# A change to a kernel

A Trainium2 kernel in raw Bass. Each change is traced through the code before it is run; then its result is given, and at the end why.

## The inputs

From the reference program:

~~~python
kernel_name = 'mk_hybrid_d2_jaxref_r8_0c78fb'
~~~

The reference program's inputs, by name, type and shape:

~~~text
L0_attn_a_x: float32 [4, 512, 128]
L0_attn_a_Wq: float32 [4, 128, 128]
L0_attn_a_Wk: float32 [4, 128, 128]
L0_attn_a_Wv: float32 [4, 128, 128]
L0_attn_a_Wo: float32 [4, 128, 128]
L0_attn_a_bo: float32 [4, 128]
L0_attn_a_ln1_g: float32 [4, 128]
L0_attn_a_ln1_b: float32 [4, 128]
L0_attn_a_W1: float32 [4, 128, 512]
L0_attn_a_b1: float32 [4, 512]
L0_attn_a_W2: float32 [4, 512, 128]
L0_attn_a_b2: float32 [4, 128]
L0_attn_a_ln2_g: float32 [4, 128]
L0_attn_a_ln2_b: float32 [4, 128]
L0_attn_b_w_attn: float32 [128, 384]
L0_attn_b_w_proj: float32 [128, 128]
L0_attn_b_embk: float32 [128, 8]
L0_attn_b_embv: float32 [128, 8]
L0_ffn_Wg: float32 [128, 8]
L0_ffn_bg: float32 [8]
L0_ffn_We: float32 [8, 128, 128]
L0_ffn_be: float32 [8, 128]
L1_attn_a_Wq: float32 [128, 128]
L1_attn_a_bq: float32 [128]
L1_attn_a_Wk: float32 [128, 128]
L1_attn_a_bk: float32 [128]
L1_attn_a_Wv: float32 [128, 128]
L1_attn_a_bv: float32 [128]
L1_attn_a_Wo: float32 [128, 128]
L1_attn_a_bo: float32 [128]
L1_attn_a_rel_k_emb: float32 [257, 8]
L1_attn_a_rel_v_emb: float32 [257, 8]
L1_attn_b_Wq: float32 [128, 128]
L1_attn_b_bq: float32 [128]
L1_attn_b_Wk: float32 [128, 128]
L1_attn_b_bk: float32 [128]
L1_attn_b_Wv: float32 [128, 128]
L1_attn_b_bv: float32 [128]
L1_attn_b_k_kernel: float32 [128, 256]
L1_attn_b_k_D: float32 [128]
L1_attn_b_ssm_kernel: float32 [128, 256]
L1_attn_b_D: float32 [128]
L1_attn_b_Wo: float32 [128, 128]
L1_attn_b_bo: float32 [128]
L1_ffn_wqkv: float32 [2, 128, 1536]
L1_ffn_q_scale: float32 [2, 64]
L1_ffn_k_scale: float32 [2, 64]
L1_ffn_wo: float32 [2, 512, 128]
L1_ffn_ln_g: float32 [2, 128]
L1_ffn_ln_b: float32 [2, 128]
L1_ffn_w1: float32 [2, 128, 682]
L1_ffn_b1: float32 [2, 682]
L1_ffn_w2: float32 [2, 341, 128]
L1_ffn_b2: float32 [2, 128]
~~~

## The kernel

This version passes the check below. Parts that the changes do not touch are left out, as marked.

~~~python
from contextlib import ExitStack
import concourse.bass as bass
from concourse import mybir
F32 = mybir.dt.float32
F32R = mybir.dt.float32r
ALU = mybir.AluOpType
ACT = mybir.ActivationFunctionType
AX = mybir.AxisListType
P = 128
C = 4
T = 512
NT = T // P
BANKS = 8
NEG = -1.0e30
EPS = 1e-5
DEPTH_A, DH_A, LOC, BUCKET = 4, 16, 4, 64
NB_A = T // BUCKET
HID_A = 4 * P
HEADS_R, D_R, QG = 16, 8, 8
GROUPS = T // QG
TILES = C * GROUPS
CHUNKS = TILES // 4
BATCH = 16
BATCHES = TILES // BATCH
SCORES, TURN, EMBED, CHOSEN = 6, 8, 10, 12
FOLDS, VALUES = ((24, 26), (18, 26)), 24
STEPS = TILES + BATCH + 2
assert STEPS % 2 == 0
ET_W = 2 * T - QG
EV_LO, EV_W = 2 * P, 3 * P
SEG, NEAR_W = 3 * P + QG, 6 * P + QG
EXPERTS = 8
DEPTH_W, HEADS_W, D_W, WIN = 2, 8, 64, 64
PAIRS = HEADS_W // 2
HID_W, HT_W = 341, 3
TAPS, DFT = 256, 384
FT = DFT // P
def columns(parts):
    at, out = 0, {}
    for name, width in parts:
        out[name] = (at, width)
        at += width
    return out, at
CONST, CONST_W = columns([
    ("ident", 128), ("mean", 128), ("ones", 128), ("pair_ones", 128), ("own_query", 128), ("fold", 128),
    ("zeros", 64), ("spread_mask", 16), ("repeat", 192), ("causal_query", 128), ("causal_rows", 248), ("diag_query", 128), ("local_mask", 256),
    ("swap_mask", 64), ("window_mask", 192), ("linear_mask", 64), ("lower", 64), ("eps", 4)])
EXACT_W = sum(CONST[name][1] for name in ("repeat", "causal_query", "causal_rows"))
WORK_W, LOW = 23328, 16168
WA, WA_W = columns([
    ("q_loc", 128), ("k_loc", 128), ("qkv", 256), ("o", 128), ("w1", HID_A), ("w2", HID_A),
    ("bo", 1), ("g1", 1), ("b1n", 1), ("b1", 4), ("b2", 1), ("g2", 1), ("b2n", 1)])
WE, WE_W = columns([("experts", EXPERTS * P), ("gate", EXPERTS), ("be", P), ("bg", EXPERTS)])
WR, WR_W = columns([("q", 128), ("k", 128), ("v", 128), ("o", 128), ("bq", 1), ("bk", 1), ("bv", 1), ("bo", 1)])
WW, WW_W = columns([
    ("q", 512), ("k", 512), ("v", 512), ("o", 512),
    ("w1a", HT_W * P), ("w1g", HT_W * P), ("w2", HT_W * P),
    ("qs", 1), ("ks", 1), ("g", 1), ("b", 1), ("b1a", HT_W), ("b1g", HT_W), ("b2", 1)])
WH, WH_W = columns([("q", 128), ("k", 128), ("v", 128), ("o", 128), ("kernels", 2 * TAPS),
                    ("bq", 1), ("bk", 1), ("bv", 1), ("bo", 1), ("k_D", 1), ("D", 1)])
SLOT = max(WA_W, WE_W, WR_W, WW_W, WH_W)
LOADS = ["A0", "A1", "A2", "A3", "E", "R0", "E", "R1", "W0", "W1", "H", "W0", "W1"]
class Step:
    def __init__(self, kind, n, k, load, stream, norm, updated, shift, affine, rotations, c=0, w=0, i=0, half=0, which=0, conv=0,
                 x="", pt=0, hp=0, src="", via="", dst="", gain=None, table=None, name="", u=0, tile=None):
        self.kind, self.n, self.k = kind, n, k
        self.load, self.stream, self.norm, self.shift = load, stream, norm, shift
        self.updated = updated
        self.affine, self.rotations = affine, rotations
        self.c, self.w, self.i = c, w, i
        self.half, self.which, self.conv = half, which, conv
        self.x, self.pt, self.hp = x, pt, hp
        self.src, self.via, self.dst = src, via, dst
        self.gain, self.table, self.name = gain, table, name
        self.u, self.tile = u, tile
STREAM = (("stream_done", 1, 1),)
def each(name, per, n=None):
    return tuple((name, per, i + 1) for i in range(n or per))
LAST_READ = {
    "enter": STREAM,
    "norm_mean": (("norm_centered", 1, 1),),
    "norm_scale": (("norm_rstd", 1, 1),),
    "a_project": (("a_local_copied", LOC + 1, LOC), ("a_local_copied", LOC + 1, LOC + 1)) + each("a_token_copied", 2),
    "a_context": (("a_q_turned", 1, 1), ("a_context_read", 1, 1)),
    "a_scores": each("a_scored", LOC),
    "a_turn": (("a_turned_act", 1, 1), ("a_turned_dve", 1, 1)),
    "a_values": (("a_normalised", 1, 1),),
    "a_out": (("a_heads", 1, 1),) + STREAM,
    "a_mlp": each("a_gelu", 4) + STREAM,
    "gate": (("gate_copied", 1, 1),),
    "gate_turn": each("gate_turned", C),
    "expert": tuple(("expert_scaled", 16, 2 * (4 * e + 3) + a + 1) for a in range(2) for e in range(2)),
    "expert_out": STREAM,
    "r_project": (("r_q_copied", 1, 1), ("r_keys_split", 1, 1), ("r_values_copied", 1, 1)),
    "r_out": STREAM,
    "w_rotate": (("w_sin", 1, 1),),
    "w_length": (("w_inverse", 1, 1),),
    "w_value": (("w_v_copied", 1, 1),),
    "w_scores": (("w_scored", 4, 3), ("w_scored", 4, 4)),
    "w_turn": (("w_turned_act", 1, 1), ("w_turned_dve", 1, 1)),
    "w_values": (("w_heads_copied", 1, 1),),
    "w_out": STREAM,
    "w_mlp": tuple((x, HT_W, j + 1) for j in range(HT_W) for x in ("w_gelu", "w_gated")) + STREAM,
    "h_kernels": (("h_taps", 1, 1),) + each("h_spectra", 4),
    "h_project": each("h_projected", 3),
    "h_turn": (("h_turned", 1, 1),),
    "h_forward": each("h_transformed", 2),
    "h_inverse": (("h_convolved", 1, 1),),
    "h_out": STREAM,
    "leave": (("token_out_done", 1, 1),)}
HELD = (6, 7)
SHORT = (0, 1, 2, 3, 4, 5)
def make_plan():
    plan, seen, released = [], {}, []
    banks, before, newest = [], [], [-1] * BANKS
    state = {"tile": 0, "stream": 0, "load": -1, "pool": range(BANKS)}
    lane_norm, lane_shift, lane_stream = [-1] * C, [-1] * C, [0] * C
    def add(kind, load=None, **more):
        n = seen.get(kind, 0)
        seen[kind] = n + 1
        lane = more.get("c", 0)
        if kind == "norm_mean":
            lane_norm[lane] += 1
        if kind == "shift":
            lane_shift[lane] += 1
        step = Step(kind, n, state["tile"], load=state["load"] if load is None else load, stream=state["stream"],
                    norm=lane_norm[lane], updated=tuple(lane_stream),
                    shift=lane_shift[lane], affine=seen.get("affine", 0),
                    rotations=seen.get("w_add", 0), **more)
        if kind == "norm_scale" and more["gain"]:
            seen["affine"] = seen.get("affine", 0) + 1
        if kind == "core":
            step.tile = tuple(newest)
        for name, a, b in LAST_READ.get(kind, ()):
            b_ = min(HELD if kind == "w_values" else state["pool"], key=lambda one: (newest[one], one))
            banks.append(b_)
            before.append(newest[b_])
            newest[b_] = len(released)
            released.append((name, state["stream"] + 1 if name == "stream_done" else a * n + b))
        state["tile"] += len(LAST_READ.get(kind, ()))
        if kind in ("enter", "a_out", "a_mlp", "expert_out", "r_out", "w_out", "w_mlp", "h_out", "fold"):
            state["stream"] += 1
            lane_stream[lane] = state["stream"]
        plan.append(step)
        return step
    def weights():
        state["load"] += 1
        add("weights", name=LOADS[state["load"]])
    def norm(**how):
        for c in range(C):
            add("norm_mean", c=c, **how)
        for c in range(C):
            add("norm_scale", c=c, **how)
    def stage_a():
        first = dict(src="inner", via="norm", dst="normed", gain=("g1", "b1n"), table=WA)
        second = dict(src="inner", via="stream", dst="normed", gain=("g2", "b2n"), table=WA)
        weights()
        norm(**first)
        for layer in range(DEPTH_A):
            load = state["load"]
            for i in range(C * NT + 3):
                c, w = divmod(i, NT)
                if i == 0:
                    add("a_project", c=0)
                if i < C * NT:
                    add("a_scores", c=c, w=w, i=i)
                if i == 0:
                    add("a_linear", c=0)
                if w == 3 and c + 1 < C:
                    add("a_linear", c=c + 1)
                if 1 <= i <= C * NT:
                    add("a_turn", c=(i - 1) // NT, w=(i - 1) % NT, i=i - 1)
                if 2 <= i <= C * NT + 1:
                    add("a_values", c=(i - 2) // NT, w=(i - 2) % NT, i=i - 2)
                if w == 1 and c < C:
                    add("a_context", c=c)
                if w == 2 and c + 1 < C:
                    add("a_project", c=c + 1)
                if w == 2 and 1 <= c:
                    add("a_out", c=c - 1)
                if layer and i == 0:
                    add("norm_scale", c=2, **first)
                    add("norm_mean", c=3, **first)
                if layer and i == 1:
                    add("norm_scale", c=3, **first)
                if w == 3 and 1 <= c:
                    add("norm_mean", c=c - 1, **second)
                if w == 0 and 2 <= c:
                    add("norm_scale", c=c - 2, **second)
            add("norm_mean", c=3, **second)
            add("a_mlp", c=0)
            add("norm_scale", c=3, **second)
            add("a_mlp", c=1)
            if layer < DEPTH_A - 1:
                weights()
                if layer == 0:
                    add("tables", which=0)
                first["via"] = "stream"
                add("norm_mean", c=0, **first)
                add("a_mlp", c=2, load=load)
                add("norm_scale", c=0, **first)
                add("norm_mean", c=1, **first)
                add("a_mlp", c=3, load=load)
                add("norm_scale", c=1, **first)
                add("norm_mean", c=2, **first)
            else:
                add("a_mlp", c=2)
                add("a_mlp", c=3)
        for c in range(C):
            add("fold", c=c)
    def stage_e():
        weights()
        norm(src="outer", via="stream", dst="normed", gain=None, table=None)
        add("gate")
        if seen["gate"] == 2:
            add("tables", which=1)
        for c in range(C):
            for half in range(2):
                add("expert", c=c, half=half)
                if c == 0 and half == 0:
                    add("gate_turn")
            add("expert_out", c=c)
    def stage_r(which):
        weights()
        norm(src="outer", via="stream", dst="normed", gain=None, table=None)
        for c in range(C):
            add("r_project", c=c, which=which)
        add("core", which=which)
        for c in range(C):
            add("r_out", c=c, which=which)
    def stage_w():
        of_shifted = dict(src="shifted", via="shift", dst="normed", gain=("g", "b"), table=WW)
        weights()
        if seen.get("shift", 0) == 0:
            add("tables", which=2)
        for c in range(C):
            add("shift", c=c, via="norm")
        for layer in range(DEPTH_W):
            load = state["load"]
            state["pool"] = SHORT
            items = [(c, x, pt) for c in range(C) for pt in range(PAIRS) for x in ("q", "k")]
            slot, newest_in = [], {}
            for r, (c, x, pt) in enumerate(items):
                slot.append(next(one for one in ((c - 1) % C, c) if not slot or one != slot[-1]))
            def rotate(r):
                c, x, pt = items[r]
                add("w_rotate", c=c, x=x, pt=pt, which=slot[r])
            def length(r):
                c, x, pt = items[r]
                add("w_length", c=c, x=x, pt=pt, which=slot[r], i=r - newest_in.get(slot[r], r - C))
                newest_in[slot[r]] = r
            def scale(r):
                c, x, pt = items[r]
                add("w_scale", c=c, x=x, pt=pt, which=slot[r])
            def added(r):
                c, x, pt = items[r]
                add("w_add", c=c, x=x, pt=pt, which=slot[r])
            lane_items, lane_pairs = 2 * PAIRS, PAIRS * NT // 2
            for j in range(lane_items + 3):
                if j >= 3:
                    scale(j - 3)
                if j < lane_items:
                    rotate(j)
                    added(j)
                if 1 <= j <= lane_items:
                    length(j - 1)
                if j == lane_items:
                    for a in range(NT):
                        add("w_value", c=0, i=a)
            pairs = [(c, i, hp) for c in range(C) for hp in range(PAIRS) for i in range(0, NT, 2)]
            first, held = seen.get("w_scores", 0), None
# ... lines 272 to 280 stand in the diff
                    lane, i, hp = pairs[j]
                    add("w_scores", c=lane, i=i, hp=hp)
                if r < C * lane_items:
                    rotate(r)
                if j < len(pairs):
                    add("w_exps", c=lane, i=i, hp=hp)
                if 1 <= j <= len(pairs):
                    lane, i, hp = pairs[j - 1]
                    add("w_turn", c=lane, i=i, hp=hp)
                if r < C * lane_items:
# ... lines 291 to 296 stand in the diff
                    lane, i, hp = pairs[j - 2]
                    if i == 0:
                        held = add("w_values", c=lane, i=i, hp=hp, u=first + j - 2)
                    else:
                        add("w_values_on", c=lane, i=i, hp=hp, u=first + j - 2, tile=held)
                        add("w_heads", c=lane, hp=hp, tile=held)
                if c and at == 2:
                    add("w_out", c=c - 1)
                if 0 < c < C and at == 2:
                    add("shift", c=c - 1, via="stream")
                if 0 < c < C and at == 4:
                    add("norm_mean", c=c - 1, **of_shifted)
                if 0 < c < C and at == 6:
                    add("norm_scale", c=c - 1, **of_shifted)
            state["pool"] = range(BANKS)
            add("shift", c=3, via="stream")
            add("w_mlp", c=0)
            add("norm_mean", c=3, **of_shifted)
            add("w_mlp", c=1)
            add("norm_scale", c=3, **of_shifted)
            if layer < DEPTH_W - 1:
                weights()
                add("shift", c=0, via="stream")
                add("w_mlp", c=2, load=load)
                add("shift", c=1, via="stream")
                add("w_mlp", c=3, load=load)
                add("shift", c=2, via="stream")
                add("shift", c=3, via="stream")
            else:
                add("w_mlp", c=2)
                add("w_mlp", c=3)
        for c in range(C):
            add("fold", c=c)
    def stage_h():
        weights()
        add("h_kernels")
        norm(src="outer", via="stream", dst="normed", gain=None, table=None)
        for c in range(C):
            add("h_project", c=c)
        for conv in range(2):
            for c in range(C):
                add("h_turn", c=c, conv=conv)
                add("h_forward", c=c, conv=conv)
                if c:
                    add("h_inverse", c=c - 1, conv=conv)
            add("h_inverse", c=C - 1, conv=conv)
        for c in range(C):
            add("h_out", c=c)
    for c in range(C):
        add("enter", c=c)
    norm(src="outer", via="stream", dst="inner", gain=None, table=None)
    stage_a()
    stage_e()
    stage_r(0)
    stage_e()
    stage_r(1)
    norm(src="outer", via="stream", dst="inner", gain=None, table=None)
    stage_w()
    stage_h()
    norm(src="outer", via="stream", dst="inner", gain=None, table=None)
    stage_w()
    for c in range(C):
        add("leave", c=c)
    return plan, released, banks, before
class Tile:
    def __init__(self, which, G):
        self.which, self.G, self.g = which, G, G % BATCH
        self.at = which * TILES + G
        self.batch = G // BATCH
        self.lane, self.block = divmod(self.batch, NT)
        self.group = BATCH * self.block + self.g
        self.nk = NT if which else self.block + 1
        self.slot = G // QG % 3
        self.cols = slice(QG * (G % QG), QG * (G % QG + 1))
def halves_of(batch):
    first, second = 2 * batch % 3, (2 * batch + 1) % 3
    return (0, 64) if first < second else (64, 0)
def hybrid_network(nc, ins, scratch, out):
    plan, released, bank_of, tile_before = make_plan()
    ctx = ExitStack()
    with ctx:
# ... lines 378 to 462 left out
        at = WR_W + 2048 + T
# ... lines 464 to 497 left out
        def wt(step, table_, name, lo=0, width=None):
            a, w = table_[name]
            s = slots[step.load % 2]
# ... lines 501 to 511 left out
        def source_ready(eng, s, c):
            if s.via == "shift":
                eng.wait_ge(sem("shift_done"), C * s.shift + c + 1)
            elif s.via == "norm":
                eng.wait_ge(sem("norm_done"), C * (s.norm - (s.kind == "norm_mean")) + c + 1)
            else:
                eng.wait_ge(sem("stream_done"), s.updated[c])
        def reached(eng, name, count):
            if not isinstance(count, int) or count > 0:
                eng.wait_ge(sem(name), count)
# ... lines 522 to 534 left out
        def weights_here(eng, s):
            eng.wait_ge(sem(f"slot{s.load % 2}_loaded"), 16 * (s.load // 2 + 1))
        @block.sync
        def _(sp):
            stage_ends = {}
            for s in plan:
                if s.load >= 0 and s.kind not in ("weights", "tables"):
                    stage_ends[s.load] = s.stream + (s.kind in ("fold", "a_mlp", "expert_out", "r_out", "w_mlp", "h_out"))
            def tables(s):
                if s.which < 2:
# ... lines 545 to 575 left out
                    for j in range(2 * QG):
                        shift = QG - 1 - j % QG
                        sp.dma_start(key_table[D_R * j:D_R * j + D_R, 0:wide], ET8[0:D_R, shift:shift + wide])\
# ... lines 579 to 595 left out
            def weights(s):
                if s.load >= 2:
                    sp.wait_ge(sem("stream_done"), stage_ends[s.load - 2])
                src = ins["w" + s.name]
                sp.dma_start(slots[s.load % 2][:, 0:src.shape[1]], src).then_inc(sem(f"slot{s.load % 2}_loaded"), 16)
# ... lines 601 to 614 left out
            order = [s for s in plan if s.kind == "enter"] + [s for s in plan if s.kind == "weights"][:2]
            loads = {s.load: s for s in plan if s.kind == "weights"}
            for s in plan:
                if s.kind == "w_rotate" and s.load + 1 in loads and loads[s.load + 1] not in order:
                    order.append(loads[s.load + 1])
                if s.kind in ("weights", "tables", "leave", "w_rotate") and s not in order:
                    order.append(s)
            for s in order:
                {"tables": tables, "weights": weights, "enter": enter, "leave": leave, "w_rotate": w_rotate}[s.kind](s)
            sp.wait_ge(sem("out_written"), 16 * C)
        @block.tensor
        def _(pe):
# ... lines 627 to 639 left out
            def leave(s):
                pe.wait_ge(sem("stream_done"), s.stream - C + s.c + 1)
# ... lines 642 to 651 left out
            def a_project(s):
                pe.wait_ge(sem("norm_done"), C * s.norm + s.c + 1)
# ... lines 654 to 722 left out
            def a_mlp(s):
                pe.wait_ge(sem("norm_done"), C * s.norm + s.c + 1)
# ... lines 725 to 731 left out
            def gate(s):
                o = take(s.k)
                for c in range(C):
                    pe.wait_ge(sem("norm_done"), C * s.norm + c + 1)
# ... lines 736 to 760 left out
            def r_project(s):
                pe.wait_ge(sem("norm_done"), C * s.norm + s.c + 1)
# ... lines 763 to 769 left out
            def core(s):
# ... lines 771 to 782 left out
                def spread(t):
                    if t.g % 4 == 0:
                        Q = t.at // 4
                        pe.wait_ge(sem("r_spread"), 2 * Q + 2)
                        if s.which:
                            pe.wait_ge(sem("r_keys_spread"), 2 * (Q - CHUNKS) + 2)
                            reached(pe, "r_position_copied", 4 * folds_before(1, t.G + SCORES - 2))
# ... lines 790 to 804 left out
                def scores(t):
                    Q, o = t.at // 4, bank[t.G % 2]
                    reached(pe, "r_exp", t.at - 1)
                    mine = slice((t.g % 4) * P, (t.g % 4 + 1) * P)
                    for half, keys_ in ((0, KR_HI), (0, KR_LO), (1, KR_HI)):
                        mm(o[:, 0:t.nk * P], A4[:, half, Q % 2, mine], keys_[:, t.lane, 0:t.nk * P],
# ... lines 811 to 820 left out
                def turn(t):
                    pe.wait_ge(sem("r_normal"), t.at + 1)
                    reached(pe, "r_turn_copied", t.at - 1)
# ... lines 824 to 827 left out
                def embedded(t):
                    pe.wait_ge(sem("r_turn_copied"), t.at + 1)
                    reached(pe, "r_chosen", t.at - 1)
# ... lines 831 to 846 left out
                def values(T_):
# ... lines 848 to 850 left out
                    lane, block = divmod(k, NT)
# ... lines 852 to 855 left out
                    if part == 0:
                        pe.wait_ge(sem("r_values_spread"), 4 * (C * s.which + lane) + 4)
                        reached(pe, "r_head_copied", BATCHES * s.which + k)
# ... lines 859 to 864 left out
                def fold(T_):
                    for half, lag in enumerate(FOLDS[s.which]):
# ... lines 867 to 877 left out
                        else:
                            pe.wait_ge(sem("r_diagonal"), min(CHUNKS * 2, CHUNKS + (T_ - 4) // 4 + 1))
                            reached(pe, "r_position_copied", 4 * folds_before(s.which, T_))
# ... lines 881 to 902 left out
            def w_rotate(s):
                pe.wait_ge(sem("shift_done"), C * s.shift + s.c + 1)
# ... lines 905 to 910 left out
            def w_scores(s):
                pe.wait_ge(sem("w_scaled"), 8 * (s.n // 8) + 2 * s.hp + 2)
                banks = [take(s.k + a) for a in range(2)]
                for u in range(2):
                    i = s.i + u
                    lo = 0 if i else WIN
                    for a in range(2):
                        rows_ = slice(D_W * a, D_W * a + D_W)
                        last = mm(banks[a][:, 256 * u + WIN + lo:256 * u + 256], QW[rows_, s.hp, i * P:(i + 1) * P],
                                  KW[rows_, s.hp, i * P - WIN + lo:(i + 1) * P])
                        if u:
                            last.then_inc(tile_full, 1)
            def w_turn(s):
                pe.wait_ge(sem("w_weighed"), s.n + 1)
# ... lines 925 to 931 left out
            def head_values(s, o):
                pe.wait_ge(sem("w_turned_act"), s.u + 1)
                pe.wait_ge(sem("w_turned_dve"), s.u + 1)
                for u in range(2):
                    i = s.i + u
                    for blk in range(0 if i else 1, 2):
                        for a in range(2):
                            h = 2 * s.hp + a
# ... lines 940 to 943 left out
            def w_values(s):
                if s.hp == 0:
# ... lines 946 to 955 left out
            def w_mlp(s):
                pe.wait_ge(sem("norm_done"), C * s.norm + s.c + 1)
# ... lines 958 to 981 left out
            def h_project(s):
                pe.wait_ge(sem("norm_done"), C * s.norm + s.c + 1)
                for j, x in enumerate("kvq"):
                    mm(take(s.k + j)[:, :], wt(s, WH, x), normed[:, s.c, :]).then_inc(tile_full, 1)
            def h_turn(s):
                if s.conv == 0:
# ... lines 988 to 1021 left out
            for s in plan:
                if s.kind in parts:
                    parts[s.kind](s)
        @block.scalar
        def _(act):
# ... lines 1027 to 1109 left out
            def w_rotate(s):
                if s.c == 0 and s.pt == 0 and s.x == "q":
                    act.wait_ge(sem("norm_done"), C * (s.norm + 1))
                full(s.k)
                act.activation(SQW[:, s.which, :], tile_of(s.k)[:, :], ACT.Square).then_inc(sem("w_squared"), 1)
            def w_length(s):
# ... lines 1116 to 1119 left out
                reached(act, "w_scaled", s.n - s.i + 1)
# ... lines 1121 to 1139 left out
            def w_heads(s):
                act.wait_ge(sem("w_valued"), s.n + 1)
                copy(AW[:, s.hp, :], tile_of(s.tile.k)[:, :]).then_inc(sem("w_heads_copied"), 1)
# ... lines 1143 to 1168 left out
            for s in plan:
                if s.kind in parts:
                    parts[s.kind](s)
        @block.vector
        def _(dve):
# ... lines 1174 to 1215 left out
            def add_residual(s, k, stream, bias=None):
                o = full(k)[:, :]
                if bias is None:
                    step = dve.tensor_tensor(stream[:, s.c, :], o, stream[:, s.c, :], ALU.add)
                else:
                    step = dve.scalar_tensor_tensor(out=stream[:, s.c, :], in0=o, scalar=bias, in1=stream[:, s.c, :],
                                                    op0=ALU.add, op1=ALU.add)
                step.then_inc(sem("stream_done"), 1)
            def fold(s):
                dve.wait_ge(sem("stream_done"), s.stream)
# ... lines 1226 to 1364 left out
            def core(s):
# ... lines 1366 to 1371 left out
                def chosen(t):
                    half = t.G // QG % 2
                    dve.wait_ge(sem("r_embedded"), t.at + 1)
                    if t.G % QG == 0:
                        reached(dve, "r_folded", 2 * BATCHES * s.which + 2 * (t.batch - 1) + half + 1 if t.batch else 0)
# ... lines 1377 to 1391 left out
                def position_copy(T_):
                    for half, lag in enumerate(FOLDS[s.which]):
# ... lines 1394 to 1397 left out
                        lane, block = divmod(k, NT)
                        to = block * P + 64 * half
                        rows_ = slice(32 * lane, 32 * lane + 32)
# ... lines 1401 to 1409 left out
                def head_copy(T_):
# ... lines 1411 to 1416 left out
                    lane, block = divmod(k, NT)
                    places = [(0, 0, P)] if halves_of(k)[0] == 0 else [(0, 64, 64), (64, 0, 64)]
                    for to, src, n in places:
                        dst, o = centered[:, lane, block * P + to:block * P + to + n], bank[7][:, src:src + n]
# ... lines 1421 to 1438 left out
                add_residual(s, s.k, outer, wt(s, WR, "bo") if s.which else None)
            def w_rotate(s):
                t = 0 if s.x == "q" else 2
                if s.n == 0:
                    dve.wait_ge(sem("rotary_loaded"), 16)
                reached(dve, "w_scaled", s.n - 2)
                dve.wait_ge(sem("w_squared"), s.n + 1)
                dve.scalar_tensor_tensor(out=R1[:, s.n % 3, :], in0=full(s.k)[:, :], scalar=wt(s, WW, s.x + "s"),
                                         in1=rotary[:, t, :], op0=ALU.mult, op1=ALU.mult).then_inc(sem("w_cos"), 1)
                dve.scalar_tensor_tensor(out=RS[:, s.n % 3, :], in0=full(s.k)[:, :], scalar=wt(s, WW, s.x + "s"),
                                         in1=rotary[:, t + 1, :], op0=ALU.mult, op1=ALU.mult).then_inc(sem("w_sin"), 1)
            def w_scale(s):
                dve.wait_ge(sem("w_added"), s.n + 1)
                dve.wait_ge(sem("w_inverse"), s.n + 1)
                dve.scalar_tensor_tensor(out=(QW if s.x == "q" else KW)[:, s.pt, :], in0=RNW[:, s.which, :], scalar=1e12,
                                         in1=R1[:, s.n % 3, :], op0=ALU.min, op1=ALU.mult).then_inc(sem("w_scaled"), 1)
            def w_scores(s):
                small = small_w[:, s.n % 4]
                banks = [full(s.k + a) for a in range(2)]
                for u in range(2):
                    lo = 64 if s.i + u else P
                    for a in range(2):
                        one = 2 * u + a
                        dve.tensor_tensor_reduce(out=PW[:, s.n % 3, one, lo:256], in0=banks[a][:, 256 * u + lo:256 * u + 256],
                                                 in1=k_("window_mask")[:, lo - 64:192], scale=-8.0, scalar=3e38,
                                                 op0=ALU.add, op1=ALU.min, accum_out=small[:, one:one + 1])\
                            .then_inc(sem("w_scored"), 1)
            def w_turn(s):
                o = full(s.k + 1)
                dve.tensor_copy(TW[:, s.n % 2, 1], o[:, :]).then_inc(sem("w_turned_dve"), 1)
            def w_weigh(s):
                dve.wait_ge(sem("w_exp"), s.n + 1)
                dve.reciprocal(small_w[:, s.n % 4, 8:12], small_w[:, s.n % 4, 4:8]).then_inc(sem("w_inverted"), 1)
            def w_out(s):
                add_residual(s, s.k, inner)
            def w_mlp(s):
                for j in range(HT_W):
                    o = full(s.k + 2 * j + 1)[:, :]
                    dve.wait_ge(sem("w_gelu"), HT_W * s.n + j + 1)
                    dve.scalar_tensor_tensor(out=HW[:, s.n % 2, j, :], in0=o, scalar=wt(s, WW, "b1a", j, 1),
                                             in1=GW[:, s.n % 2, j, :], op0=ALU.add, op1=ALU.mult).then_inc(sem("w_gated"), 1)
                add_residual(s, s.k + 2 * HT_W, inner, wt(s, WW, "b2"))
            def h_forward(s):
                dve.wait_ge(sem("h_spectra"), 4)
                dve.wait_ge(sem("h_transformed"), 2 * (s.n + 1))
                for part, m in ((0, M1), (1, M2)):
                    last = dve.tensor_tensor(m[:, s.n % 2], bc(XH[:, s.n % 2, part, :].unsqueeze(1), [P, 2, DFT]),
                                             SPEC[:, s.conv], ALU.mult)
                last.then_inc(sem("h_multiplied"), 1)
            def h_inverse(s):
                k = KH[:, s.c, :]
                dve.scalar_tensor_tensor(out=k, in0=k, scalar=wt(s, WH, "D" if s.conv else "k_D"), in1=full(s.k)[:, :],
                                         op0=ALU.mult, op1=ALU.add).then_inc(sem("h_convolved"), 1)
                dve.wait_ge(sem("h_convolved"), s.n + 1)
                if s.conv == 0:
                    dve.tensor_tensor(k, k, VH[:, s.c, :], ALU.mult).then_inc(sem("h_kv"), 1)
                else:
                    dve.tensor_tensor(VH[:, s.c, :], k, QH[:, s.c, :], ALU.mult).then_inc(sem("h_gated"), 1)
            def h_out(s):
                add_residual(s, s.k, outer, wt(s, WH, "bo"))
            parts = dict(weights=lambda s: weights_here(dve, s), tables=tables, enter=enter, leave=leave, norm_mean=norm_mean, norm_scale=norm_scale, fold=fold, a_project=a_project,
                         a_linear=a_linear, a_context=a_context, a_scores=a_scores, a_turn=a_turn, a_values=a_values,
                         a_out=a_out, a_mlp=a_mlp, gate=gate, expert=expert, expert_out=expert_out, r_project=r_project,
                         core=core, r_out=r_out, w_rotate=w_rotate, w_scale=w_scale, w_scores=w_scores, w_turn=w_turn,
                         w_weigh=w_weigh, w_out=w_out, w_mlp=w_mlp, h_forward=h_forward, h_inverse=h_inverse, h_out=h_out)
            dve.wait_ge(sem("const_loaded"), 16)
            for s in plan:
                if s.kind in parts:
                    parts[s.kind](s)
        @block.gpsimd
        def _(pool):
            half = P // 2
            def norm_scale(s):
                if s.gain:
                    if s.affine == 0:
                        pool.memset(QL, 0.0).then_inc(sem("a_q_cleared"), 1)
                        pool.wait_ge(sem("a_q_cleared"), 1)
                    pool.wait_ge(sem("norm_scaled"), s.affine + 1)
                    a = streams[s.dst][:, s.c, :]
                    pool.tensor_scalar(a, a, wt(s, s.table, s.gain[1]), None, ALU.add).then_inc(sem("norm_done"), 1)
                    pool.wait_ge(sem("norm_done"), C * s.norm + s.c + 1)
            def shift(s):
                reached(pool, "w_added", s.rotations)
                source_ready(pool, s, s.c)
                if s.n == 0:
                    pool.memset(shifted[half:P, :, 0:1], 0.0).then_inc(sem("first_cleared"), 1)
                    pool.wait_ge(sem("first_cleared"), 1)
                if s.c == 0 and s.via == "norm":
                    for lane in range(C):
                        source_ready(pool, s, lane)
                    stage = s.n // (2 * DEPTH_W * C)
                    pool.memset(PW.rearrange("p a b t -> p (a b) t")[:, :, 0:P], 0.0).then_inc(sem("pad_cleared"), 1)
                    pool.wait_ge(sem("pad_cleared"), stage + 1)
                pool.tensor_copy(shifted[0:half, s.c, :], inner[0:half, s.c, :])
                pool.tensor_copy(shifted[half:P, s.c, 1:T], inner[half:P, s.c, 0:T - 1]).then_inc(sem("shift_done"), 1)
                pool.wait_ge(sem("shift_done"), s.n + 1)
            def gate(s):
                if s.n == 0:
                    pool.wait_ge(sem("value_table"), 32)
                    rows_ = value_table.rearrange("p (x d) -> p x d", d=D_R)
                    pool.tensor_tensor(rows_, rows_, bc(far_before[:, 0:D_R].unsqueeze(1), [P, EV_W, D_R]), ALU.subtract)\
                        .then_inc(sem("value_table_relative"), 1)
            def core(s):
                pool.wait_ge(sem("r_q_copied"), C * (s.which + 1))
                pool.wait_ge(sem("r_values_copied"), C * (s.which + 1))
                if s.which:
                    pool.memset(centered[:, :, :], 0.0).then_inc(sem("r_heads_cleared"), 1)
                pool.memset(VS, 0.0).then_inc(sem("r_values_cleared"), 1)
                pool.wait_ge(sem("r_values_cleared"), s.which + 1)
                def spread(t):
                    Q, half, first = t.at // 4, t.g % 2, t.group - t.g % 4
                    queries = (QR_HI, QR_LO)[half]
                    if t.g % 4 == 2 and t.G >= 8:
                        pool.wait_ge(sem("r_scores"), t.at - t.G % 4 - 4)
                    if t.g % 4 >= 2:
                        one_lane = queries[:, t.lane, first * QG:(first + 4) * QG]
                        pool.tensor_tensor(A4[:, half, Q % 2, :].rearrange("p (t h) -> p t h", h=HEADS_R),
                                           bc(one_lane.unsqueeze(2), [P, 4 * QG, HEADS_R]),
                                           bc(k_("spread_mask").unsqueeze(1), [P, 4 * QG, HEADS_R]), ALU.mult)\
                            .then_inc(sem("r_spread" if s.which == 0 else "r_keys_spread"), 1)
                    elif s.which:
                        if Q >= CHUNKS + 2:
                            pool.wait_ge(sem("r_repeated"), Q - 1)
                        by_token = queries[:, :, first * QG:(first + 4) * QG].rearrange("p l t -> p t l")
                        mask = k_("swap_mask")[:, HEADS_R * t.lane:HEADS_R * (t.lane + 1)].rearrange("p (l m) -> p l m", l=C)
                        wide = [P, 4 * QG, C, HEADS_R // C]
                        pool.tensor_tensor(AX4[:, half, Q % 2, :].rearrange("p (t l m) -> p t l m", t=4 * QG, l=C),
                                           bc(by_token.unsqueeze(3), wide), bc(mask.unsqueeze(1), wide), ALU.mult)\
                            .then_inc(sem("r_spread"), 1)
                def lane_values(T_):
                    lane, rest = divmod(T_ - (BATCH + 2), NT * BATCH)
                    if T_ == 0:
                        lane, rest = 0, 0
                    elif rest or not 1 <= lane < C:
                        return
                    if lane:
                        pool.wait_ge(sem("r_values"), BATCHES * s.which + NT * lane)
                    for i in range(4):
                        dst = VS[:, :, :, i, D_R * i:D_R * i + D_R].rearrange("p b s d -> p (b s) d")
                        src = VR[:, lane].rearrange("p b (s x) -> p (b s) x", s=4)[:, :, D_R * i:D_R * i + D_R]
                        if s.which:
                            step = pool.tensor_copy(dst, src)
                        else:
                            step = pool.tensor_tensor(dst, src, bc(far_before[:, 0:D_R].unsqueeze(1), [P, 4 * NT, D_R]), ALU.add)
                        step.then_inc(sem("r_values_spread"), 1)
                for T_, st in core_steps(s.which):
                    lane_values(T_)
                    st(spread, 0)
                    st(spread, -1)
            def w_weigh(s):
                pool.wait_ge(sem("w_inverted"), s.n + 1)
                row = PW[:, s.n % 3, :, 64:256]
                pool.tensor_tensor(row, row, bc(small_w[:, s.n % 4, 8:12].unsqueeze(2), [P, 4, 192]), ALU.mult).then_inc(sem("w_weighed"), 1)
            def w_add(s):
                pool.wait_ge(sem("w_cos"), s.n + 1)
                pool.wait_ge(sem(f"w_swapped{s.n % 3}"), 64 * (s.n // 3 + 1))
                pool.tensor_tensor(R1[:, s.n % 3, :], R1[:, s.n % 3, :], R2[:, s.n % 3, :], ALU.add).then_inc(sem("w_added"), 1)
            def h_forward(s):
                b = s.n % 2
                pool.wait_ge(sem("h_multiplied"), s.n + 1)
                pool.tensor_tensor(YH[:, b, 0, :], M1[:, b, 0, :], M2[:, b, 1, :], ALU.subtract).then_inc(sem("h_product"), 1)
                pool.tensor_tensor(YH[:, b, 1, :], M1[:, b, 1, :], M2[:, b, 0, :], ALU.add).then_inc(sem("h_product"), 1)
            parts = dict(weights=lambda s: weights_here(pool, s), norm_scale=norm_scale, shift=shift, gate=gate, core=core, w_weigh=w_weigh, w_add=w_add, h_forward=h_forward)
            pool.wait_ge(sem("const_loaded"), 16)
            for s in plan:
                if s.kind in parts:
                    parts[s.kind](s)
# ... lines 1606 to 1610 left out
        at, w = CONST[name]
# ... lines 1612 to 1711 left out
def kernel(**inputs):
# ... lines 1713 to 1718 left out
    aps = {name: nc.dram_tensor("in_" + name, a.shape, F32, kind="ExternalInput").ap() for name, a in arrays.items()}
    for pair in ("embk", "embv"):
        aps[pair] = [aps[pair + "0"], aps[pair + "1"]]
    scratch = [nc.dram_tensor(f"embv_padded{w}", (2 * T, D_R), F32, kind="Internal").ap() for w in range(2)]
    out = nc.dram_tensor("out", (C, T, P), F32, kind="ExternalOutput").ap()
# ... lines 1724 to 1726 left out
~~~

## The check

Each version is built for the chip and then run in the instruction-level simulator with its race detector on. The run must end, and the outputs must be finite and agree with the reference within bounds. A version can fail by a data race, a semaphore race, a deadlock, NaN or inf, wrong values, a read of memory that it has not written, or a refusal by the build. The simulator fills memory that was never written with NaN and refuses most reads of bytes that still belong to an earlier tile. The race detector takes semaphore waits and drains, with what follows from them, as order. Queue order serves between TensorE's matmuls and transposes, except in the row-tile case below; on another engine it does not order a compute instruction's write after an earlier compute instruction's read, whatever the distance. It also counts as data races, when nothing orders them, two engines on one PSUM bank and 32-partition quadrant, reads included; two matmuls from different row tiles of one tiling mode into one bank and quadrant; and two Pool instructions in which different Q7 cores both read or both write the same 16 partitions, the cores being counted from each operand's start partition. A wait on an engine's compute instruction covers its earlier compute instructions. Most reads of SBUF or PSUM bytes last written under another tensor's name are refused, padding included.

## Change 1, to the kernel above

~~~diff
--- before.py
+++ after.py
@@ -272,9 +272,6 @@
             for j in range(len(pairs) + 3):
                 c, at = divmod(j, lane_pairs)
                 r = lane_items + j
-                if 1 <= j <= len(pairs):
-                    lane, i, hp = pairs[j - 1]
-                    add("w_weigh", c=lane, i=i, hp=hp)
                 if lane_items <= r - 1 < C * lane_items:
                     added(r - 1)
                 if j < len(pairs):
@@ -291,6 +288,9 @@
                     length(r)
                 if lane_items <= r - 2 < C * lane_items:
                     scale(r - 2)
+                if j < len(pairs):
+                    lane, i, hp = pairs[j]
+                    add("w_weigh", c=lane, i=i, hp=hp)
                 if c + 1 < C and at in (3, 4, 5, 6):
                     add("w_value", c=c + 1, i=at - 3)
                 if 2 <= j <= len(pairs) + 1:
~~~

### Trace

1. Hunks.
- Hunk 1 removes `add("w_weigh")` for `pairs[j - 1]` from the head of trip j of the pair loop in `stage_w`.
- Hunk 2 adds `add("w_weigh")` for `pairs[j]` after `scale(r - 2)` in trip j. Touched: order on the Vector and Pool queues; `small_w[:, n % 4]`, `PW[:, n % 3]`; semaphores `w_exp`, `w_inverted`, `w_weighed`. `w_weigh` is not in `LAST_READ`, so no PSUM tile or bank changes.

2. Counts. `pairs` has 4·4·2 = 32 entries. Before: j = 1..32 added pairs 0..31. After: j = 0..31 adds pairs 0..31. `s.n` per pair is unchanged, so the waits `s.n + 1` and slots `% 3`, `% 4` are unchanged. `weigh` bodies use only `s.n`. The reassignment of `lane, i, hp` is harmless: the `w_values` block reassigns them from `pairs[j - 2]`, and `w_value` uses `c`, `at`.

3. What does weigh(j) step over? Old place: first step of trip j+1. New place: trip j after `scale(r - 2)`. Steps between the two: `w_value`, `w_values`/`w_values_on`/`w_heads`, `w_out`, `shift`, `norm_mean`, `norm_scale`. weigh(j) now precedes only these. It still follows `w_scores(j)`, `w_exps(j)`, `w_turn(j-1)`, `length(r)`, `scale(r-2)`, and still precedes `added(r)` of trip j+1.

4. Vector queue. Trip j: scores(j), rotate(r), turn(j-1), scale(r-2), weigh(j), then any `w_out`, `norm_mean`, `norm_scale`. The Vector `parts` has no `w_value` or `w_values`. In trips with none of the three (j = 0..9, at = 1, 3, 5, 7; at = 0) the Vector order is identical to before. It differs at j = 10, 18, 26 (`w_out`), j = 12, 20, 28 (`norm_mean`), j = 14, 22, 30 (`norm_scale`). j = 34 has `w_out` for lane 3 with no weigh in either version.

5. Deadlock on Vector? weigh(j) does `dve.wait_ge(sem("w_exp"), s.n + 1)`. `w_exps(j)` sits earlier in the plan, in trip j ahead of `w_turn`. Its Scalar body is left out. TensorE, Scalar, Vector and Pool walk `plan` in order, and in the passing version the steps up to `w_exps(j)` could depend on steps placed before them, or on weigh steps of pairs below j, which remain earlier. A dependence of `w_exps(10)` on `w_out` of the same trip would need a forward wait, and none is printed; the printed TensorE `w_scores` waits on `w_scaled` ≥ 8·(n//8)+2·hp+2, for j = 10 (lane 1, hp = 1): 12, i.e. item 11, scaled at r−2 = 11, j = 5. The SP queue takes `w_rotate`, `weights`, in unchanged order. No cycle forms.

6. Pool queue. It holds `w_add`, `w_weigh`, `shift`, `norm_scale`. At j = 10: old order add(r−1), shift(0), weigh(10), add; new: add, weigh(10), shift(0), add. At j = 14: weigh(14) now precedes `norm_scale`. weigh waits `w_inverted` ≥ n+1, produced by Vector weigh(j), which needs nothing from this `shift`: step 5. `shift` waits on `stream_done` from `w_out`, which Vector issues after weigh(10), and `w_added` ≥ `s.rotations`, count unchanged. Both are reachable.

7. Lost ordering through the skipped waits? Vector `reciprocal` reads `small_w[.., 4:8]` after `w_exp` and writes `[8:12]` of slot n%4, last read by Pool weigh(n−4). Chain: Pool weigh(n−4) increments `w_weighed`, TensorE `w_turn(n-4)` waits on it, Vector `w_turn(n-4)` calls `full(s.k + 1)` in trip j−3, before weigh(j). This chain exists in every trip and does not pass through `w_out` or the norms. Pool weigh(j) rewrites `PW[:, n % 3, :, 64:256]` in place after `w_inverted`, which follows `w_exp`, which covers the writers of that slot. Its reader, TensorE `w_turn`, waits `w_weighed` ≥ n+1.

8. Do the overtaken steps suffer? `w_out`, `shift` and the norms now come after one more wait, so they gain order. They touch neither `PW` nor `small_w`; the `PW` memset in `shift` runs only for `via == "norm"`, before the loop. The aliasing of work buffers is in the left-out lines; weigh steps ran both before and after these steps already, on all three `PW` slots in turn.

9. Pool neighbours. The Trainium skill, GPSIMD Engine Reference, warns that consecutive Pool instructions do not hold the Q7 cores together. New pair at j = 10: weigh(10), then the `shift` copies. weigh starts at partition 0 on `PW` and `small_w`; the copy `shifted[half:P]` from `inner[half:P]` touches other bytes, and `shift` ends with its own `shift_done` wait before the next add. New pair shift→add and norm_scale→add: each ends with a wait on its own semaphore. norm_scale after weigh: both span 128 partitions from 0, disjoint buffers.

10. Semaphores. `w_inverted` and `w_weighed` each have one incrementing engine, in unchanged n order, so each wait is met by one increment.

11. Forecast. The move passes only steps with unrelated buffers, and all waits of weigh point to earlier plan steps or to the Vector half of the same step. Riskiest access: the earlier `reciprocal` into `small_w[:, n % 4, 8:12]`, closed by `dve.wait_ge(sem("w_exp"), s.n + 1)` and the `w_weighed` → `w_turn` → `full` chain. The version should pass.

Verdict before the run: it passes the check (chance of passing: 90 in 100).

### Result

The version failed with a data race.

~~~text
RaceCondition: Serialization hazard (Pool instruction with Q7 core 4 reading SBUF partitions 64-79 then Pool instruction with Q7 core 0 reading SBUF partitions 64-79): the earlier instruction is Pool instruction #497 and engine Pool is only synchronized with Pool instructions through #496 when the current instruction issues; two Q7 cores both reading, or both writing, the same 16 SBUF partitions at the same time can corrupt data and hang the Pool engine (seen on trn2 hardware). Make the Pool engine wait for the earlier instruction's completion before it issues the current one.
Earlier instruction:
I-39575 :  PL TensorTensor wait:S[w_inverted]>=11 out=[dt.float32@work_set+13888:[[23328, 128], [256, 4], [1, 192]]] in=[dt.float32@work_set+13888:[[23328, 128], [256, 4], [1, 192]], dt.float32@work_set+20000:[[23328, 128], [1, 4], [0, 192]]] op=AluOpType.mult  update:S[w_weighed]++1
Current instruction:
I-39579 :  PL TensorCopy out=[dt.float32@shifted_set+131073:[[2048, 64], [1, 511]]] in=[dt.float32@inner_set+131072:[[2048, 64], [1, 511]]]  update:S[shift_done]++1
~~~

## Trying a fix

Pool #497, waiting for w_inverted >= 11, is weigh(10). Its core 4 reads partitions 64-79. The current TensorCopy is the second copy of shift for lane 0, reading inner from partition 64, so its core 0 reads 64-79. Step 9 named this pair but compared bytes, not cores. At j = 10 item 17 is added, then weigh(10), then shift. The shift waits for w_added >= 18, which reaches only the add before weigh, and for stream_done, which does not depend on weigh(10). Formerly weigh(9) preceded that add and was covered. The inserted w_weigh line sets it off; j = 18 and 26 repeat it. One repair is to make Pool wait for weigh's completion before shift. Inside w_weigh the count is simply s.n + 1; shift carries no count of weighs.

~~~diff
--- before.py
+++ after.py
@@ -1590,4 +1590,5 @@
                 row = PW[:, s.n % 3, :, 64:256]
                 pool.tensor_tensor(row, row, bc(small_w[:, s.n % 4, 8:12].unsqueeze(2), [P, 4, 192]), ALU.mult).then_inc(sem("w_weighed"), 1)
+                pool.wait_ge(sem("w_weighed"), s.n + 1)
             def w_add(s):
                 pool.wait_ge(sem("w_cos"), s.n + 1)
~~~

Each weigh now completes before any later Pool instruction, so all three shifts inside the pair loop are covered, in both layers and both stages. The awaited increment comes from the instruction just issued, and Pool alone raises w_weighed, so the wait adds no cycle and no semaphore race. Vector keeps the changed order, whose waits point to the same or earlier plan steps. The remaining risk is a hazard in left-out Scalar bodies or buffer aliases that the first message hid. Chance of passing: 93 in 100.

The patched version passed the check.

The pass confirms that making Pool wait for the completion of weigh closes the hazard at j = 10, 18 and 26; the patched version was not run on a chip. The change is kept whole. The patch adds more order than needed: each of the 32 weighs per layer holds back the next Pool instruction, `w_add` included, though per layer only the three shifts inside the pair loop need it. The shift of lane 3 after the loop also follows a weigh, but its `stream_done` wait follows TensorE `w_turn(31)`, which waited for that weigh. A wait in `shift` would suffice by the code.

## Why change 1 failed

The deciding rule comes from the check and the message: Q7 cores are counted from an operand's start partition, and two different cores may not both read the same 16 partitions unordered, even in disjoint buffers. Before the change, `reached(pool, "w_added", s.rotations)` in `shift` covered the preceding weigh at j = 10 and 18, because a wait on an engine's compute instruction covers its earlier compute instructions. At j = 26 no add follows weigh(25), as the last one stands in trip 24. There the `stream_done` wait gave the cover: TensorE `w_turn(25)` waits for `w_weighed` and stands ahead of `w_out` in its queue. After the change neither wait reaches the weigh of the same trip, whose `w_turn` comes one trip later. The message cites corruption and hangs on trn2.

The trace in hindsight. Step 9 found the pair and dismissed it: "the copy `shifted[half:P]` from `inner[half:P]` touches other bytes". It assumed that disjoint buffers suffice. It examined the `shift_done` wait that ends `shift`, not the waits that open it; asking which of those covers the Pool instruction now ahead of a copy starting at `half` would have shown none.

Step 8's answer is wrong for `shift`: "they gain order" leaves out the order that is lost. The extra wait on `w_inverted` gates the start of Pool weigh(10), not its completion, and the waits that open `shift` no longer cover the weigh just ahead of it. Step 11 named the Vector `reciprocal` as the riskiest access; that access is not in the message, and the patched version passed with its chain unchanged. The forecast that the version should pass was wrong. The counts of steps 2, 4 and 5 recount correctly.

To carry over. When a reordering gives a Pool instruction a new predecessor, compare the start partitions of the operands that both read, and of those that both write: where different Q7 cores, counted from those starts, meet on the same 16 partitions, find a wait that covers the predecessor's completion, even if the buffers are disjoint. Do the same for earlier Pool instructions that have lost their covering wait.
